# Two transformer layers of attention followed by expert-choice mixture of experts

A Trainium2 kernel in raw Bass, and a series of changes to it. Each change is traced through the code, then its result is given.

Each layer runs an attention part over eight batches and then `experts`, which applies a shared expert to 16 half-batch groups and 16 routed experts to gathered tokens. In the attention parts SP loads and stores x, DVE and Pool normalise it, PE transposes and multiplies, and ACT and DVE empty PSUM. The routing of batch i - 1 (second normalisation into `xn2`, transposes into `turn`, logits in `lg`, softmax) is interleaved with batch i, and batch 7 is routed after the loop. Within a block, cross-engine order comes from counting semaphores, many of whose awaited values grow with the batch or group index, such as `xn_stored`, `xn2_ready`, `out_added` and `logits_taken`.

## The inputs

The reference program's inputs, by name, type and shape:

~~~text
L0_attn_a_hidden_states: float32 [8, 1024, 256]
L0_attn_a_W_basis: float32 [64, 256]
L0_attn_a_W_v: float32 [256, 256]
L0_attn_a_b_v: float32 [256]
L0_attn_a_W_o: float32 [256, 256]
L0_attn_a_b_o: float32 [256]
L0_attn_b_Wq: float32 [256, 256]
L0_attn_b_bq: float32 [256]
L0_attn_b_Wk: float32 [256, 256]
L0_attn_b_bk: float32 [256]
L0_attn_b_Wv: float32 [256, 256]
L0_attn_b_bv: float32 [256]
L0_attn_b_Wo: float32 [256, 256]
L0_attn_b_bo: float32 [256]
L0_attn_b_nrope_freq: float32 [1]
L0_ffn_gate_w: float32 [16, 256]
L0_ffn_Wg: float32 [16, 512, 256]
L0_ffn_Wu: float32 [16, 512, 256]
L0_ffn_Wd: float32 [16, 256, 512]
L0_ffn_Ws_g: float32 [512, 256]
L0_ffn_Ws_u: float32 [512, 256]
L0_ffn_Ws_d: float32 [256, 512]
~~~

## The kernel

This version passes the check below. Parts that the changes do not touch are left out, as marked.

~~~python
from contextlib import ExitStack
import concourse.bass as bass
from concourse import mybir
from concourse.alu_op_type import AluOpType as ALU
ACT = mybir.ActivationFunctionType
AX = mybir.AxisListType
F32 = mybir.dt.float32
F32R = mybir.dt.float32r
BF16 = mybir.dt.bfloat16
U32 = mybir.dt.uint32
P = 128
B, S, D = 8, 1024, 256
T = S // P
KD = D // P
BANK = 512
HALVES = S // BANK
TH = BANK // P
E, F = 16, 512
CAP = S * 2 // E
EPS = 1e-5
class Ring:
    def __init__(self, sem, name, views, keys):
# ... lines 23 to 30 left out
    def view(self, key):
        return self.views[self.at[key] % self.n]
    def full(self, key):
        return self.full_of[self.at[key] % self.n]
    def emptied(self, key):
        return self.emptied_of[self.at[key] % self.n]
    def uses(self, key, i):
        return i * self.per + self.at[key] // self.n
def spread(row, *shape):
    return row.partition_broadcast(P)
def high(ap):
    return ap.bitcast(F32)
def three_products(pe, out, lhs, lhs_low, rhs, rhs_low, ks, last=True, first=True):
    n = 0
    total = 3 * len(ks)
# ... lines 46 to 50 left out
class Frame:
    def __init__(self, nc, ctx, tag, dram, x_in, x_out, xn_out, ident, gate, scores, one_norm=False):
        self.nc, self.x_in, self.x_out, self.xn_out = nc, x_in, x_out, xn_out
        self.ident, self.gate, self.scores = ident, gate, scores
        def sb(name, shape, dt=F32):
            return ctx.enter_context(nc.sbuf_tensor(f"{tag}_{name}", shape, dt))
        def sem(name):
            return ctx.enter_context(nc.semaphore(f"{tag}_{name}"))
# ... lines 59 to 66 left out
        self.rstd = sb("rstd", [P, T])
        self.minus_half = sb("minus_half", [P, T])
        self.one_norm = one_norm
        self.xn2 = self.xn if one_norm else sb("xn2", [P, T, D])
        self.stats2 = sb("stats2", [P, T, 6])
        self.mv2 = sb("mv2", [P, T, 2])
        self.rstd2 = sb("rstd2", [P, T])
        self.xn2t = sb("xn2t", [P, KD, P])
        self.logits = sb("logits", [P, T, E])
        self.shifted = sb("shifted", [P, T, E])
        self.expd = sb("expd", [P, T, E])
        self.peak = sb("peak", [P, T])
        self.total = sb("total", [P, T])
        self.share = sb("share", [P, T])
        self.x_loaded = sem("x_loaded")
        self.passed = sem("passed")
        self.const_loaded = sem("const_loaded")
        self.half_set = sem("half_set")
        self.stats_done = sem("stats_done")
        self.mv_done = sem("mv_done")
        self.var_done = sem("var_done")
        self.rstd_done = sem("rstd_done")
        self.xn_ready = sem("xn_ready")
        self.xb_ready = sem("xb_ready")
        self.xt_high_ready = sem("xt_high_ready")
        self.out_full = sem("out_full")
        self.out_added = sem("out_added")
        self.x1_stored = sem("x1_stored")
        self.xn_stored = sem("xn_stored")
        self.stats2_done = sem("stats2_done")
        self.mv2_done = sem("mv2_done")
        self.var2_done = sem("var2_done")
        self.rstd2_done = sem("rstd2_done")
        self.xn2_ready = sem("xn2_ready")
        self.turn_full = sem("turn_full")
        self.turned = sem("turned")
        self.logits_full = sem("logits_full")
        self.logits_taken = sem("logits_taken")
        self.peak_done = sem("peak_done")
        self.shifted_done = sem("shifted_done")
        self.exp_done = sem("exp_done")
        self.total_done = sem("total_done")
        self.share_done = sem("share_done")
        self.scores_done = sem("scores_done")
    def memory(self, psum_bank):
        self.out = psum_bank[:, 0:D]
        self.turn = psum_bank[:, D:2 * D].rearrange("p (k t) -> p k t", k=KD)
        self.lg = psum_bank[:, D:D + E]
    def sp_load(self, sp, i):
        sp.dma_start(self.x[:, bass.ds(i % 2, 1), :, :].rearrange("p a t d -> p (a t) d"),
                     self.x_in[bass.ds(i, 1)].rearrange("a (t p) d -> p (a t) d", p=P)).then_inc(self.x_loaded, 16)
    def sp_store_x1(self, sp, i):
        sp.wait_ge(self.out_added, T * (i + 1))
        sp.sem_inc(self.passed, 1)
        sp.dma_start(self.x_out[bass.ds(i, 1)].rearrange("a (t p) d -> p (a t) d", p=P),
                     self.x[:, bass.ds(i % 2, 1), :, :].rearrange("p a t d -> p (a t) d")).then_inc(self.x1_stored, 16)
    def sp_store_xn(self, sp, r):
        sp.wait_ge(self.xn2_ready, T * (r + 1))
        sp.sem_inc(self.passed, 1)
        sp.dma_start(self.xn_out[bass.ds(r, 1)].rearrange("a (t p) d -> p (a t) d", p=P),
                     self.xn2[:, :, :]).then_inc(self.xn_stored, 16)
    def sp_all(self, sp, more=lambda i: None):
        self.sp_load(sp, 0)
        sp.wait_ge(self.x_loaded, 16)
        self.sp_load(sp, 1)
        more(0)
        self.sp_store_x1(sp, 0)
        sp.wait_ge(self.x1_stored, 16)
        with sp.Fori(1, B - 1) as i:
            sp.wait_ge(self.stats2_done, T * i)
            sp.wait_ge(self.xn2_ready, T * i)
            sp.wait_ge(self.x_loaded, 16 * (i + 1))
            sp.sem_inc(self.passed, 1)
            self.sp_load(sp, i + 1)
            self.sp_store_xn(sp, i - 1)
            more(i)
            self.sp_store_x1(sp, i)
            sp.wait_ge(self.x1_stored, 16 * (i + 1))
            sp.sem_inc(self.passed, 1)
            sp.wait_ge(self.xn_stored, 16 * i)
            sp.sem_inc(self.passed, 1)
        self.sp_store_xn(sp, B - 2)
        more(B - 1)
        self.sp_store_x1(sp, B - 1)
        sp.wait_ge(self.xn_stored, 16 * (B - 1))
        self.sp_store_xn(sp, B - 1)
        sp.wait_ge(self.x1_stored, 16 * B)
        sp.wait_ge(self.xn_stored, 16 * B)
    def dve_stats(self, dve, i):
        dve.wait_ge(self.x_loaded, 16 * (i + 1))
        for t in range(T):
            dve.bn_stats(self.stats[:, t, :],
                         self.x[:, bass.ds(i % 2, 1), t, :]).then_inc(self.stats_done, 1)
        dve.wait_ge(self.stats_done, T * (i + 1))
        dve.sem_inc(self.passed, 1)
        for t in range(T):
            dve.bn_aggr(self.mv[:, t, :], self.stats[:, t, :]).then_inc(self.mv_done, 1)
    def pool_rstd(self, pool, i):
        pool.wait_ge(self.mv_done, T * (i + 1))
        pool.sem_inc(self.passed, 1)
        pool.tensor_scalar(self.rstd[:, :], self.mv[:, :, 1], EPS, None, ALU.add).then_inc(self.var_done, 1)
        pool.wait_ge(self.var_done, i + 1)
        pool.tensor_tensor(self.rstd[:, :], self.rstd[:, :], self.minus_half[:, :], ALU.pow)\
            .then_inc(self.rstd_done, 1)
    def dve_norm(self, dve, i):
        dve.wait_ge(self.rstd_done, i + 1)
        if self.one_norm and not isinstance(i, int):
            dve.wait_ge(self.xn_stored, 16 * (i - 1))
        for t in range(T):
            dve.tensor_scalar(self.xn[:, t, :], self.x[:, bass.ds(i % 2, 1), t, :],
                              self.mv[:, t, 0:1], self.rstd[:, t:t + 1],
                              ALU.subtract, ALU.mult).then_inc(self.xn_ready, 1)
    def pool_bias(self, pool, i):
        pool.wait_ge(self.xn_ready, T * (i + 1))
        for t in range(T):
            x = self.x[:, bass.ds(i % 2, 1), t, :]
            pool.tensor_tensor(x, x, self.bias_out[:, :].unsqueeze(1), ALU.add).then_inc(self.xb_ready, 1)
    def pe_turn(self, pe, ring, i):
        for h in range(HALVES):
            for k in range(KD):
                key = ("x", k, h)
                pe.wait_ge(ring.emptied(key), ring.uses(key, i))
                pe.wait_ge(self.xn_ready, T * i + TH * (h + 1))
                for t in range(TH):
                    ins = pe.transpose(ring.view(key)[:, t * P:(t + 1) * P],
                                       self.xn[:, TH * h + t, k * P:(k + 1) * P], self.ident[:, :])
                ins.then_inc(ring.full(key), 1)
    def act_turn(self, act, ring, i):
        for h in range(HALVES):
            for k in range(KD):
                key = ("x", k, h)
                act.wait_ge(ring.full(key), ring.uses(key, i) + 1)
                act.activation(self.xt_high[:, k, h * BANK:(h + 1) * BANK], ring.view(key), ACT.Copy)\
                    .then_inc(self.xt_high_ready, 1)
    def dve_turn(self, dve, ring, i):
        for h in range(HALVES):
            for k in range(KD):
# ... lines 204 to 209 left out
    def pe_wait_turned(self, pe, ring, i):
        for h in range(HALVES):
            for k in range(KD):
                key = ("x", k, h)
                pe.wait_ge(ring.emptied(key), ring.uses(key, i) + 1)
    def pe_out(self, pe, i, t, y, w):
        pe.wait_ge(self.out_added, T * i + t)
        for k in range(KD):
            ins = pe.matmul(self.out, y(k), w(k), start=(k == 0), stop=(k == KD - 1))
        ins.then_inc(self.out_full, 1)
    def dve_out(self, dve, i, t):
        dve.wait_ge(self.out_full, T * i + t + 1)
        dve.wait_ge(self.xb_ready, T * i + t + 1)
        x = self.x[:, bass.ds(i % 2, 1), t, :]
        dve.tensor_tensor(x, self.out.unsqueeze(1), x, ALU.add).then_inc(self.out_added, 1)
    def dve_stats2(self, dve, r):
        dve.wait_ge(self.out_added, T * (r + 1))
        for t in range(T):
            dve.bn_stats(self.stats2[:, t, :],
                         self.x[:, bass.ds(r % 2, 1), t, :]).then_inc(self.stats2_done, 1)
        dve.wait_ge(self.stats2_done, T * (r + 1))
        dve.sem_inc(self.passed, 1)
        for t in range(T):
            dve.bn_aggr(self.mv2[:, t, :], self.stats2[:, t, :]).then_inc(self.mv2_done, 1)
    def pool_rstd2(self, pool, r):
        pool.wait_ge(self.mv2_done, T * (r + 1))
        pool.sem_inc(self.passed, 1)
        pool.tensor_scalar(self.rstd2[:, :], self.mv2[:, :, 1], EPS, None, ALU.add).then_inc(self.var2_done, 1)
        pool.wait_ge(self.var2_done, r + 1)
        pool.tensor_tensor(self.rstd2[:, :], self.rstd2[:, :], self.minus_half[:, :], ALU.pow)\
            .then_inc(self.rstd2_done, 1)
    def dve_norm2(self, dve, r):
        dve.wait_ge(self.rstd2_done, r + 1)
        dve.wait_ge(self.xn_stored, 16 * r)
        for t in range(T):
            dve.tensor_scalar(self.xn2[:, t, :], self.x[:, bass.ds(r % 2, 1), t, :],
                              self.mv2[:, t, 0:1], self.rstd2[:, t:t + 1],
                              ALU.subtract, ALU.mult).then_inc(self.xn2_ready, 1)
    def pe_route_turn(self, pe, r, t):
        pe.wait_ge(self.xn2_ready, T * r + t + 1)
        pe.wait_ge(self.logits_taken, T * r + t)
        for k in range(KD):
            ins = pe.transpose(self.turn[:, k, :], self.xn2[:, t, k * P:(k + 1) * P], self.ident[:, :])
        ins.then_inc(self.turn_full, 1)
    def act_route_turn(self, act, r, t):
        act.wait_ge(self.turn_full, T * r + t + 1)
        act.activation(self.xn2t[:, :, :], self.turn, ACT.Copy).then_inc(self.turned, 1)
    def pe_route_logits(self, pe, r, t):
        pe.wait_ge(self.turned, T * r + t + 1)
        for k in range(KD):
            ins = pe.matmul(self.lg, self.xn2t[:, k, :], self.gate[:, k, :], start=(k == 0), stop=(k == KD - 1))
        ins.then_inc(self.logits_full, 1)
    def dve_route_logits(self, dve, r, t):
        dve.wait_ge(self.logits_full, T * r + t + 1)
        dve.tensor_copy(self.logits[:, t, :], self.lg).then_inc(self.logits_taken, 1)
    def dve_softmax(self, dve, r):
        dve.wait_ge(self.logits_taken, T * (r + 1))
        dve.tensor_reduce(self.peak[:, :], self.logits[:, :, :], AX.X, ALU.max).then_inc(self.peak_done, 1)
        dve.wait_ge(self.peak_done, r + 1)
        dve.tensor_tensor(self.shifted[:, :, :], self.logits[:, :, :],
                          self.peak[:, :].unsqueeze(2).to_broadcast([P, T, E]), ALU.subtract)\
            .then_inc(self.shifted_done, 1)
    def act_softmax(self, act, r):
        act.wait_ge(self.shifted_done, r + 1)
        act.activation(self.expd[:, :, :], self.shifted[:, :, :], ACT.Exp).then_inc(self.exp_done, 1)
    def dve_scores(self, dve, r):
        dve.wait_ge(self.exp_done, r + 1)
        dve.tensor_reduce(self.total[:, :], self.expd[:, :, :], AX.X, ALU.add).then_inc(self.total_done, 1)
        dve.wait_ge(self.total_done, r + 1)
        dve.reciprocal(self.share[:, :], self.total[:, :]).then_inc(self.share_done, 1)
# ... lines 280 to 284 left out
R = 64
def attention_a(nc, x_in, w_basis_t, w_v_t, b_v, w_o_t, b_o, x_out, xn_out, ident, mask, gate, scores):
    with ExitStack() as ctx:
# ... lines 288 to 306 left out
        def bank(name, n=1):
            return ctx.enter_context(nc.psum_tensor(f"a_bank_{name}", [P, n * BANK], F32))
# ... lines 309 to 312 left out
        STEPS = T + 4
        def blocks(q):
            return [range(j, min(j + 4, q + 1)) for j in range(0, q + 1, 4)]
# ... lines 316 to 340 left out
        def _(pool):
# ... lines 342 to 344 left out
            def batch(i, route):
                f.pool_rstd(pool, i)
                if route:
                    f.pool_rstd2(pool, i - 1)
                f.pool_bias(pool, i)
            batch(0, False)
            with pool.Fori(1, B) as i:
                batch(i, True)
            f.pool_rstd2(pool, B - 1)
        @block.scalar
        def _(act):
# ... lines 356 to 380 left out
            def y_turned(i, q):
                key = ("y", q)
                act.wait_ge(ring_t.full(key), ring_t.uses(key, i) + 1)
                act.activation(yt[:, q % 2, :, :], ring_t.view(key)[:, 0:D].rearrange("p (k t) -> p k t", t=P),
                               ACT.Copy).then_inc(ring_t.emptied(key), 1)
# ... lines 386 to 399 left out
            batch(0, False)
            with act.Fori(1, B) as i:
                batch(i, True)
            for t in range(T):
                f.act_route_turn(act, B - 1, t)
            f.act_softmax(act, B - 1)
        @block.tensor
        def _(pe):
# ... lines 408 to 430 left out
            def scores_of(i, q):
# ... lines 432 to 434 left out
                for c in range(0, n, BANK):
                    e = min(c + BANK, n)
                    out = ring_s.view(key)[:, c:e]
                    pe.matmul(out, lat_high[:, rows], lat_both[:, c:e], start=True, stop=False)
                    ins = pe.matmul(out, lat_low[:, rows], lat_both[:, c:e], start=False, stop=True)
                pe.matmul(ring_s.view(key)[:, q * P:n], mask[:, 0, :], mask[:, 1, :], start=False, stop=True,
                          skip_group_check=True).then_inc(ring_s.full(key), 1)
            def turn_prob(i, q):
                key = ("s", q)
# ... lines 444 to 472 left out
            def output(i, q):
                key = ("y", q)
                pe.wait_ge(ring_t.emptied(key), ring_t.uses(key, i) + 1)
                f.pe_out(pe, i, q, lambda k: yt[:, q % 2, k, :], lambda k: w_out[:, k, :])
            def batch(i, route):
                f.pe_turn(pe, ring_t, i)
                projections(i)
                for s in range(STEPS):
                    if s < T:
                        scores_of(i, s)
                    if 0 <= s - 4 < T:
                        if route:
                            pe.wait_ge(f.logits_taken, T * (i - 1) + min(s, T))
                        output(i, s - 4)
                    if 0 <= s - 1 < T:
# ... lines 488 to 497 left out
            batch(0, False)
            with pe.Fori(1, B) as i:
                batch(i, True)
            pe.wait_ge(f.out_added, T * B)
            for t in range(T):
# ... lines 503 to 505 left out
        def _(dve):
# ... lines 507 to 577 left out
            batch(0, False)
            with dve.Fori(1, B) as i:
                batch(i, True)
            f.dve_stats2(dve, B - 1)
            f.dve_norm2(dve, B - 1)
# ... lines 583 to 586 left out
GROUPS = B * HALVES
PIECES = 6
FB = F // P
ROUNDS = CAP // 8
def experts(nc, tag, sem, x_in, xn_in, wg_t, wu_t, wd_t, sg_t, su_t, sd_t, acc, ident, scores, batch_start):
    with ExitStack() as ctx:
        def sb(name, shape, dt=F32):
            return ctx.enter_context(nc.sbuf_tensor(f"{tag}_{name}", shape, dt))
        def bank(name):
            return ctx.enter_context(nc.psum_tensor(f"{tag}_bank_{name}", [P, BANK], F32))
# ... lines 597 to 620 left out
        o_bank = [bank(f"o{n}") for n in range(2)]
        passed = sem("passed")
        w_loaded, w_high_done, w_low_done = sem("w_loaded"), sem("w_high_done"), sem("w_low_done")
        tok_loaded = [sem(f"tok_loaded{n}") for n in range(2)]
        tok_gathered = [ctx.enter_context(nc.semaphore(f"{tag}_tok_gathered{n}")) for n in range(2)]
        res_loaded = [sem(f"res_loaded{n}") for n in range(2)]
        stored = [sem(f"stored{n}") for n in range(2)]
        scattered = [ctx.enter_context(nc.semaphore(f"{tag}_scattered{n}")) for n in range(2)]
# ... lines 629 to 644 left out
        def gate(w, k, f):
            return w[:, k, f * P:(f + 1) * P]
        def up(w, k, f):
            return w[:, KD + k, f * P:(f + 1) * P]
        def down(w, f):
            return w[:, 2 * KD + f // 2, (f % 2) * D:(f % 2 + 1) * D]
        block = ctx.enter_context(nc.Block())
        @block.sync
        def _(sp):
# ... lines 654 to 656 left out
            def group(rows, n):
                return rows[bass.ds(n, 1)].rearrange("a p t d -> p (a t) d")
            def weights(g, u, d):
                for m, w in ((0, g), (KD, u)):
                    sp.dma_start(raw[:, m:m + KD, :], w.rearrange("(k p) f -> p k f", p=P)).then_inc(w_loaded, 16)
                sp.dma_start(raw[:, 2 * KD:PIECES, :].rearrange("p k (c d) -> p (k c) d", d=D),
                             d.rearrange("(k p) d -> p k d", p=P)).then_inc(w_loaded, 16)
            def load_tok(n, p):
                sp.dma_start(tok[:, p, :, :], group(xn_rows, n)).then_inc(tok_loaded[p], 16)
            def load_res(n, p):
                sp.dma_start(res[:, p, :, :], group(x_rows, n)).then_inc(res_loaded[p], 16)
            def store(n, p, b):
                for c in range(2):
                    sp.wait_ge(o_taken[c], n + 1)
                sp.sem_inc(passed, 1)
                sp.dma_start(group(acc_rows, n), res[:, p, :, :]).then_inc(stored[p], 16)
                sp.wait_ge(stored[p], 16 * (b + 1))
                sp.sem_inc(passed, 1)
            def expert(e):
                sp.wait_ge(w_high_done, PIECES * (e + 1))
                sp.wait_ge(w_low_done, PIECES * (e + 1))
                sp.sem_inc(passed, 1)
                weights(wg_t[bass.ds(e, 1)].rearrange("a d f -> (a d) f"),
                        wu_t[bass.ds(e, 1)].rearrange("a d f -> (a d) f"),
                        wd_t[bass.ds(e, 1)].rearrange("a f d -> (a f) d"))
# ... lines 682 to 686 left out
            expert(0)
            with sp.Fori(1, B) as b:
                for p in range(2):
                    for k in range(KD):
                        sp.wait_ge(turn_full[k], 2 * b + p - 1)
                        sp.sem_inc(passed, 1)
                    sp.wait_ge(tok_loaded[p], 16 * b)
                    sp.sem_inc(passed, 1)
                    load_tok(2 * b + p, p)
                    store(2 * b + p - 2, p, b - 1)
                    load_res(2 * b + p, p)
            for p in range(2):
                store(GROUPS - 2 + p, p, B - 1)
            with sp.Fori(1, E) as e:
                expert(e)
        @block.gpsimd
        def _(pool):
            def piece_low(count, slot, piece):
                pool.wait_ge(w_high_done, count)
                pool.tensor_tensor(w_low[slot][:, piece, :], raw[:, piece, :], high(w_high[slot][:, piece, :]),
                                   ALU.subtract).then_inc(w_low_done, 1)
            def gather(n, e, p):
                for k in range(KD):
                    pool.wait_ge(turn_full[k], n - 1)
                pool.sem_inc(passed, 1)
                pool.tensor_copy(take_from[:, p, :].unsqueeze(2), token[:, TH * p:TH * p + TH, bass.ds(e, 1)])\
                    .then_inc(take_set[p], 1)
                pool.wait_ge(take_set[p], e + 1)
                pool.sem_inc(passed, 1)
                for t in range(TH):
                    pool.indirect_dma_start(
# ... lines 718 to 720 left out
            def scatter(n, e, p):
                for c in range(2):
                    pool.wait_ge(o_taken[c], n + 1)
                pool.sem_inc(passed, 1)
                pool.tensor_copy(add_to[:, p, :].unsqueeze(2), token[:, TH * p:TH * p + TH, bass.ds(e, 1)])\
                    .then_inc(add_set[p], 1)
                pool.wait_ge(add_set[p], e + 1)
                pool.sem_inc(passed, 1)
                for t in range(TH):
                    pool.indirect_dma_start(
# ... lines 731 to 738 left out
            for p in range(2):
                pool.wait_ge(stored[p], 16 * B)
            def step(q, j, prepare):
                n, e, p = GROUPS + 4 * q + j, 2 * q + j // 2, j % 2
                if prepare or j < 2:
                    gather(n + 2, e + 1, p)
                    for piece in range(3 * p, 3 * p + 3):
                        piece_low(PIECES * (e + 2) + piece + 1, j // 2, piece)
                scatter(n, e, p)
            with pool.Fori(0, E // 2 - 1) as q:
                for j in range(4):
                    step(q, j, True)
            for j in range(4):
                step(E // 2 - 1, j, False)
            for p in range(2):
                pool.wait_ge(scattered[p], 16 * TH * E)
        @block.scalar
        def _(act):
            def piece_high(w, slot, piece):
                act.wait_ge(w_loaded, 48 * (w + 1))
                act.activation(w_high[slot][:, piece, :], raw[:, piece, :], ACT.Copy).then_inc(w_high_done, 1)
            def token_high(n, p):
                for k in range(KD):
                    act.wait_ge(turn_full[k], n + 1)
                    act.activation(xt_high[:, p, k, :], t_bank[k][:, :], ACT.Copy).then_inc(xt_high_done, 1)
            def gelu(n, f):
                act.wait_ge(g_full[f % 2], 2 * n + f // 2 + 1)
                act.wait_ge(h_done[f % 2], 2 * n + f // 2)
                act.activation(act_out[:, f % 2, :], g_bank[f % 2][:, :], ACT.Gelu).then_inc(gelu_done[f % 2], 1)
            def hidden_high(n, p, f):
                act.wait_ge(h_done[f % 2], 2 * n + f // 2 + 1)
                act.activation(h_high[:, p, f, :], h[:, f % 2, :], ACT.Copy).then_inc(h_high_done, 1)
            def step(n, p, turn, split=None):
                gelu(n, 0)
                gelu(n, 1)
                hidden_high(n, p, 0)
                if turn:
                    token_high(n + 1, 1 - p)
                gelu(n, 2)
                hidden_high(n, p, 1)
                gelu(n, 3)
                hidden_high(n, p, 2)
                if split is not None:
                    w, slot = split
                    for piece in range(3 * p, 3 * p + 3):
                        piece_high(w, slot, piece)
                hidden_high(n, p, 3)
            for piece in range(PIECES):
                piece_high(0, 0, piece)
            token_high(0, 0)
            for piece in range(PIECES):
                piece_high(1, 1, piece)
            with act.Fori(0, B) as b:
                for p in range(2):
                    step(2 * b + p, p, True)
            with act.Fori(0, E // 2 - 1) as q:
                for j in range(4):
                    step(GROUPS + 4 * q + j, j % 2, True, (2 * q + j // 2 + 2, j // 2))
            for j in range(4):
                q = E // 2 - 1
                step(GROUPS + 4 * q + j, j % 2, j < 3, (2 * q + 2, 0) if j < 2 else None)
        @block.tensor
        def _(pe):
            for t in range(T):
                ins = pe.transpose(o_bank[t // TH][:, (t % TH) * P:(t % TH + 1) * P],
                                   scores[:, t, :, :].rearrange("p b e -> p (b e)"), ident[:, :])
            ins.then_inc(by_expert_full, 1)
            def turn(n, p, loaded, value):
                pe.wait_ge(loaded[p], value)
                for k in range(KD):
                    pe.wait_ge(turned[k], n)
                    for t in range(TH):
                        ins = pe.transpose(t_bank[k][:, t * P:(t + 1) * P], tok[:, p, t, k * P:(k + 1) * P],
                                           ident[:, :])
                    ins.then_inc(turn_full[k], 1)
            def hidden(n, p, slot, f):
                for banks, full, read, part in ((g_bank, g_full, gelu_done, gate), (u_bank, u_full, h_done, up)):
                    pe.wait_ge(read[f % 2], 2 * n + f // 2)
                    three_products(pe, banks[f % 2][:, :],
                                   lambda k: part(w_high[slot], k, f), lambda k: part(w_low[slot], k, f),
                                   lambda k: xt_high[:, p, k, :], lambda k: xt_low[:, p, k, :],
                                   range(KD)).then_inc(full[f % 2], 1)
            def output(n, p, slot):
                pe.wait_ge(h_low_done, FB * (n + 1))
                for c in range(2):
# ... lines 824 to 830 left out
                    ins.then_inc(o_full[c], 1)
            def step(n, p, slot, before, after):
                for k in range(KD):
                    pe.wait_ge(turned[k], n + 1)
                hidden(n, p, slot, 0)
                if before is not None:
                    output(n - 1, 1 - p, before)
                hidden(n, p, slot, 1)
                if after is not None:
                    turn(n + 1, 1 - p, *after)
                hidden(n, p, slot, 2)
                hidden(n, p, slot, 3)
            def shared(b, p, first=False, last=False):
                after = (tok_gathered, 16 * TH) if last else (tok_loaded, 16 * (b + p + 1))
                step(2 * b + p, p, 0, None if first else 0, after)
            turn(0, 0, tok_loaded, 16)
            pe.wait_ge(w_low_done, PIECES)
            pe.wait_ge(by_expert_done, 2)
            shared(0, 0, first=True)
            shared(0, 1)
            with pe.Fori(1, B - 2) as b:
                for p in range(2):
                    shared(b, p)
# ... lines 854 to 860 left out
            shared(B - 1, 0)
            shared(B - 1, 1, last=True)
            def routed(q, j, last=False):
                n, e, p = GROUPS + 4 * q + j, 2 * q + j // 2, j % 2
                if p == 0:
                    pe.wait_ge(w_low_done, PIECES * (e + 2))
                after = None if last else (tok_gathered, 16 * TH * (e + 1 + p))
                step(n, p, 1 - j // 2, (0, 1, 1, 0)[j], after)
            with pe.Fori(0, E // 2 - 1) as q:
                for j in range(4):
                    routed(q, j)
# ... lines 872 to 875 left out
        def _(dve):
# ... lines 877 to 880 left out
            def token_low(n, p):
                for k in range(KD):
                    dve.wait_ge(xt_high_done, KD * n + k + 1)
                    dve.tensor_tensor(xt_low[:, p, k, :], t_bank[k][:, :], high(xt_high[:, p, k, :]),
                                      ALU.subtract).then_inc(turned[k], 1)
            def hidden(n, f):
                dve.wait_ge(gelu_done[f % 2], 2 * n + f // 2 + 1)
                dve.wait_ge(u_full[f % 2], 2 * n + f // 2 + 1)
                if not (isinstance(n, int) and FB * n + f < 2):
                    dve.wait_ge(h_low_done, FB * n + f - 1)
                dve.tensor_tensor(h[:, f % 2, :], u_bank[f % 2][:, :], act_out[:, f % 2, :], ALU.mult)\
                    .then_inc(h_done[f % 2], 1)
            def hidden_low(n, p, f):
                dve.wait_ge(h_high_done, FB * n + f + 1)
                dve.tensor_tensor(h_low[:, p, f, :], h[:, f % 2, :], high(h_high[:, p, f, :]), ALU.subtract)\
                    .then_inc(h_low_done, 1)
            def add_residual(n, p, b):
                dve.wait_ge(res_loaded[p], 16 * (b + 1))
                for c in range(2):
                    dve.wait_ge(o_full[c], n + 1)
                    rows = res[:, p, 2 * c:2 * c + 2, :]
                    dve.tensor_tensor(rows, o_bank[c][:, :].rearrange("p (t d) -> p t d", d=D), rows, ALU.add)\
                        .then_inc(o_taken[c], 1)
# ... lines 904 to 912 left out
            def largest(r):
                dve.wait_ge(replaced, r)
                dve.sem_inc(passed, 1)
                dve.max(top8[:, :], by_expert[:, :]).then_inc(max_done, 1)
            def places(r):
                dve.wait_ge(max_done, r + 1)
                dve.sem_inc(passed, 1)
                dve.max_index(at8[:, :], top8[:, :], by_expert[:, :]).then_inc(at_done, 1)
            def take(r):
                dve.wait_ge(at_done, r + 1)
                dve.sem_inc(passed, 1)
                dve.match_replace(by_expert[:, :], top8[:, :], by_expert[:, :], -1.0).then_inc(replaced, 1)
                dve.tensor_copy(top[:, bass.ds(8 * r, 8)], top8[:, :]).then_inc(kept, 1)
                dve.tensor_copy(at[:, bass.ds(8 * r, 8)], at8[:, :]).then_inc(kept, 1)
                dve.wait_ge(kept, 2 * r + 2)
            def step(n, p, finish, turn=True, rounds=()):
                hidden(n, 0)
                if finish is not None:
                    finish[0](n - 1, 1 - p, finish[1])
                if rounds:
                    largest(rounds[0])
                hidden(n, 1)
                hidden_low(n, p, 0)
                if turn:
                    token_low(n + 1, 1 - p)
                if rounds:
                    places(rounds[0])
                hidden(n, 2)
                hidden_low(n, p, 1)
                if rounds:
                    take(rounds[0])
                hidden(n, 3)
                hidden_low(n, p, 2)
                hidden_low(n, p, 3)
                for r in rounds[1:]:
                    largest(r)
                    places(r)
                    take(r)
            def shared(b, p, rounds=(), first=False):
                step(2 * b + p, p, None if first else (add_residual, b - 1 + p), rounds=rounds)
            dve.wait_ge(start_loaded, 16)
            token_low(0, 0)
            shared(0, 0, (0,), first=True)
            shared(0, 1, (1, 2))
            with dve.Fori(1, ROUNDS // 3) as b:
                shared(b, 0, (3 * b,))
                shared(b, 1, (3 * b + 1, 3 * b + 2))
# ... lines 960 to 970 left out
            def routed(q, j, first=False, last=False):
                n, e, p = GROUPS + 4 * q + j, 2 * q + j // 2, j % 2
                finish = (add_residual, B - 1) if first else (weigh, e - 1 + p)
                step(n, p, finish, turn=not last)
            for j in range(4):
                routed(0, j, first=j == 0)
            with dve.Fori(1, E // 2 - 1) as q:
                for j in range(4):
                    routed(q, j)
# ... lines 980 to 982 left out
H, HD = 4, 64
HALF = HD // 2
Q4 = HALF // 2
BASE_MIN, BASE_SPAN = 8300.0, 3400.0
PI = 3.1415925
def attention_b(nc, x_in, w_q, w_k, w_v, b_q, b_k, b_v, w_o, b_o, freq, position, exponent,
                x_out, xn_out, ident, gate, scores):
    with ExitStack() as ctx:
        f = Frame(nc, ctx, "b", None, x_in, x_out, xn_out, ident, gate, scores, one_norm=True)
        sb, sem = f.sb, f.sem
        QK = 2 * H * HD
# ... lines 994 to 1004 left out
        UNITS, STEPS_U = 4, 8
        G = UNITS * STEPS_U
        LAST = G + 15
# ... lines 1008 to 1018 left out
        def bank(name, n=1):
            return ctx.enter_context(nc.psum_tensor(f"b_bank_{name}", [P, n * BANK], F32))
# ... lines 1021 to 1024 left out
        def step_of(g):
            u = g // STEPS_U
            return u, u // 2, u % 2, (g % STEPS_U) // TH, g % TH
        def turns_prob(g):
            return g - 1 if 0 <= g - 1 < G else None
        def sums_values(g):
            return g - 9 if 0 <= g - 9 < G else None
        def turns_back(g):
            return (g - 17) // STEPS_U if g >= 17 and (g - 17) % STEPS_U == 0 and g - 17 < G else None
        def turns_forth(g):
            return (g - 18) // STEPS_U if g >= 18 and (g - 18) % STEPS_U == 0 and g - 18 < G else None
        def outputs(g):
            for c in range(HALVES):
                at = STEPS_U * (2 * c + 1) + 19
                if at <= g < at + TH:
                    return TH * c + g - at
            return None
        def route_turns(g):
            return g // 3 if g % 3 == 0 and g < 3 * T else None
        def route_logits(g):
            return g // 3 if g % 3 == 1 and g < 3 * T else None
# ... lines 1046 to 1093 left out
        LOADS = 11 * 16
        @block.gpsimd
        def _(pool):
# ... lines 1097 to 1106 left out
                def table(a):
                    return a[:, TH * c:TH * (c + 1), :].unsqueeze(2).to_broadcast([P, TH, 2 * H, Q4])
# ... lines 1109 to 1118 left out
            def batch(i, route):
                f.pool_rstd(pool, i)
                if route:
                    f.pool_rstd2(pool, i - 1)
                for c in range(HALVES):
                    rope(i, c)
                f.pool_bias(pool, i)
            batch(0, False)
            with pool.Fori(1, B) as i:
                batch(i, True)
            f.pool_rstd2(pool, B - 1)
        @block.scalar
        def _(act):
# ... lines 1132 to 1162 left out
            def take_sum(i, u):
                act.wait_ge(y_full, UNITS * i + u + 1)
                act.activation(y_sum[:, :], y_bank[:, :], ACT.Copy).then_inc(y_emptied, 1)
            def forth(i, u):
                key = ("forth", u)
                act.wait_ge(ring_t.full(key), ring_t.uses(key, i) + 1)
                act.activation(yt[:, u % 2, :], ring_t.view(key), ACT.Copy).then_inc(ring_t.emptied(key), 1)
# ... lines 1170 to 1185 left out
            batch(0, False)
            with act.Fori(1, B) as i:
                batch(i, True)
            for t in range(T):
                f.act_route_turn(act, B - 1, t)
            f.act_softmax(act, B - 1)
        @block.tensor
        def _(pe):
# ... lines 1194 to 1219 left out
            def scores_of(i, g):
# ... lines 1221 to 1224 left out
                for m in range(0, S, BANK):
                    out = ring_s.view(key)[:, m:m + BANK]
                    pe.matmul(out, q_high[:, h, rows], k_both[:, h, m:m + BANK], start=True, stop=False)
                    ins = pe.matmul(out, q_low[:, h, rows], k_both[:, h, m:m + BANK], start=False, stop=True)
                ins.then_inc(ring_s.full(key), 1)
            def turn_prob(i, g):
# ... lines 1231 to 1267 left out
            def output(i, t):
                key = ("forth", 2 * (t // TH) + 1)
                pe.wait_ge(ring_t.emptied(key), ring_t.uses(key, i) + 1)
                cols = slice((t % TH) * P, (t % TH + 1) * P)
                f.pe_out(pe, i, t, lambda k: yt[:, k, cols], lambda k: w_out[:, k, :])
            def batch(i, route):
# ... lines 1274 to 1276 left out
                for g in range(LAST):
                    if g < G:
                        scores_of(i, g)
                    if outputs(g) is not None:
                        if route:
                            pe.wait_ge(f.logits_taken, T * i)
                        output(i, outputs(g))
                    if sums_values(g) is not None:
# ... lines 1285 to 1296 left out
            batch(0, False)
            with pe.Fori(1, B) as i:
                batch(i, True)
            pe.wait_ge(f.out_added, T * B)
            for t in range(T):
# ... lines 1302 to 1304 left out
        def _(dve):
# ... lines 1306 to 1363 left out
            def prob_turned(i, g):
                u, _, _, hh, t = step_of(g)
                key = ("p", g, 1)
                dve.wait_ge(ring_t.full(key), ring_t.uses(key, i) + 1)
                dve.tensor_copy(prob_t[u % 2][hh][:, 4:8, t * P:(t + 1) * P],
                                ring_t.view(key).rearrange("p (j t) -> p j t", t=P)).then_inc(ring_t.emptied(key), 1)
# ... lines 1370 to 1406 left out
            batch(0, False)
            with dve.Fori(1, B) as i:
                batch(i, True)
            f.dve_stats2(dve, B - 1)
            f.dve_norm2(dve, B - 1)
# ... lines 1412 to 1415 left out
def two_layers(nc, x, basis_t, w_va_t, b_va, w_oa_t, b_oa, w_q, w_k, w_v, b_q, b_k, b_v, w_o, b_o, freq,
               gate_t, wg_t, wu_t, wd_t, sg_t, su_t, sd_t, identity, causal, batch_start, position, exponent, out):
    def scratch(name, rows):
        return nc.dram_tensor(name, [rows, D], F32).ap()
    def batches(a):
        return a.rearrange("(b s) d -> b s d", s=S)
    x1, xn1, x2 = scratch("x1", B * S), scratch("xn1", B * S), scratch("x2", B * S)
    x3, xn3 = scratch("x3", B * S), scratch("xn3", B * S)
    with ExitStack() as ctx:
        ident = ctx.enter_context(nc.sbuf_tensor("ident", [P, P], F32))
        gate = ctx.enter_context(nc.sbuf_tensor("gate", [P, KD, E], F32))
        scores = ctx.enter_context(nc.sbuf_tensor("scores", [P, T, B, E], F32))
        const_loaded = ctx.enter_context(nc.semaphore("const_loaded"))
        with nc.Block() as block:
            @block.sync
            def _(sp):
                sp.dma_start(ident[:, :], identity).then_inc(const_loaded, 16)
                sp.dma_start(gate[:, :, :], gate_t.rearrange("(k p) e -> p k e", p=P)).then_inc(const_loaded, 16)
                sp.wait_ge(const_loaded, 32)
        with ExitStack() as causal_ctx:
            mask = causal_ctx.enter_context(nc.sbuf_tensor("mask", [P, 2, P], BF16))
            mask_loaded = causal_ctx.enter_context(nc.semaphore("mask_loaded"))
            with nc.Block() as block:
                @block.sync
                def _(sp):
                    sp.dma_start(mask[:, :, :], causal).then_inc(mask_loaded, 16)
                    sp.wait_ge(mask_loaded, 16)
# ... lines 1443 to 1445 left out
        def sem(name):
            if name not in of_experts:
                of_experts[name] = ctx.enter_context(nc.semaphore(f"f_{name}"))
            return of_experts[name]
        experts(nc, "f1", sem, batches(x1), xn1, wg_t, wu_t, wd_t, sg_t, su_t, sd_t, x2, ident, scores, batch_start)
        attention_b(nc, batches(x2), w_q, w_k, w_v, b_q, b_k, b_v, w_o, b_o, freq, position, exponent,
                    batches(x3), batches(xn3), ident, gate, scores)
        with nc.Block() as block:
            @block.gpsimd
            def _(pool):
                for s in of_experts.values():
                    pool.sem_clear(s)
        experts(nc, "f2", sem, batches(x3), xn3, wg_t, wu_t, wd_t, sg_t, su_t, sd_t,
                out.rearrange("b s d -> (b s) d"), ident, scores, batch_start)
_TURNED = ["L0_attn_a_W_basis", "L0_attn_a_W_v", "L0_attn_a_b_v", "L0_attn_a_W_o", "L0_attn_a_b_o",
# ... lines 1461 to 1463 left out
def kernel(**inputs):
# ... lines 1465 to 1471 left out
    def give(name, a):
        a = _np.ascontiguousarray(a)
        arrays[f"in_{name}"] = a
        args.append(nc.dram_tensor(f"in_{name}", a.shape, _mybir.dt.from_np(a.dtype), kind="ExternalInput").ap())
# ... lines 1476 to 1487 left out
    give("exponent", _np.tile((-_np.arange(Q4) / Q4).astype(_np.float32), (P, 1)))
    args.append(nc.dram_tensor("out", (B, S, D), F32, kind="ExternalOutput").ap())
# ... lines 1490 to 1493 left out
~~~

## The check

Each version is built for the chip and then run in the instruction-level simulator with its race detector on. The run must end, and the outputs must be finite and agree with the reference within bounds. A version can fail by a data race (a PSUM bank conflict among them), a semaphore race, a deadlock, NaN or inf, wrong values, a read of memory that it has not written, or a refusal by the build. The simulator fills memory that was never written with NaN and refuses most reads of bytes that still belong to an earlier tile.

## Change 1, to the kernel above

~~~diff
--- before.py
+++ after.py
@@ -93,6 +93,7 @@
         self.out_added = sem("out_added")
         self.x1_stored = sem("x1_stored")
         self.xn_stored = sem("xn_stored")
+        self.xn2_free = sem("xn2_free")
         self.stats2_done = sem("stats2_done")
         self.mv2_done = sem("mv2_done")
         self.var2_done = sem("var2_done")
@@ -126,6 +127,7 @@
         sp.dma_start(self.xn_out[bass.ds(r, 1)].rearrange("a (t p) d -> p (a t) d", p=P),
                      self.xn2[:, :, :]).then_inc(self.xn_stored, 16)
     def sp_all(self, sp, more=lambda i: None):
+        sp.sem_inc(self.xn2_free, 1)
         self.sp_load(sp, 0)
         sp.wait_ge(self.x_loaded, 16)
         self.sp_load(sp, 1)
@@ -144,11 +146,12 @@
             sp.wait_ge(self.x1_stored, 16 * (i + 1))
             sp.sem_inc(self.passed, 1)
             sp.wait_ge(self.xn_stored, 16 * i)
-            sp.sem_inc(self.passed, 1)
+            sp.sem_inc(self.xn2_free, 1)
         self.sp_store_xn(sp, B - 2)
         more(B - 1)
         self.sp_store_x1(sp, B - 1)
         sp.wait_ge(self.xn_stored, 16 * (B - 1))
+        sp.sem_inc(self.xn2_free, 1)
         self.sp_store_xn(sp, B - 1)
         sp.wait_ge(self.x1_stored, 16 * B)
         sp.wait_ge(self.xn_stored, 16 * B)
@@ -171,7 +174,7 @@
     def dve_norm(self, dve, i):
         dve.wait_ge(self.rstd_done, i + 1)
         if self.one_norm and not isinstance(i, int):
-            dve.wait_ge(self.xn_stored, 16 * (i - 1))
+            dve.wait_ge(self.xn2_free, i)
         for t in range(T):
             dve.tensor_scalar(self.xn[:, t, :], self.x[:, bass.ds(i % 2, 1), t, :],
                               self.mv[:, t, 0:1], self.rstd[:, t:t + 1],
@@ -240,14 +243,15 @@
             .then_inc(self.rstd2_done, 1)
     def dve_norm2(self, dve, r):
         dve.wait_ge(self.rstd2_done, r + 1)
-        dve.wait_ge(self.xn_stored, 16 * r)
+        dve.wait_ge(self.xn2_free, r + 1)
         for t in range(T):
             dve.tensor_scalar(self.xn2[:, t, :], self.x[:, bass.ds(r % 2, 1), t, :],
                               self.mv2[:, t, 0:1], self.rstd2[:, t:t + 1],
                               ALU.subtract, ALU.mult).then_inc(self.xn2_ready, 1)
     def pe_route_turn(self, pe, r, t):
         pe.wait_ge(self.xn2_ready, T * r + t + 1)
-        pe.wait_ge(self.logits_taken, T * r + t)
+        if t > 0:
+            pe.wait_ge(self.logits_taken, T * r + t)
         for k in range(KD):
             ins = pe.transpose(self.turn[:, k, :], self.xn2[:, t, k * P:(k + 1) * P], self.ident[:, :])
         ins.then_inc(self.turn_full, 1)
@@ -788,7 +792,9 @@
             token_high(0, 0)
             for piece in range(PIECES):
                 piece_high(1, 1, piece)
-            with act.Fori(0, B) as b:
+            for p in range(2):
+                step(p, p, True)
+            with act.Fori(1, B) as b:
                 for p in range(2):
                     step(2 * b + p, p, True)
             with act.Fori(0, E // 2 - 1) as q:
~~~

The change makes dve_norm and dve_norm2 wait on xn2_free, incremented by SP, instead of xn_stored, drops pe_route_turn's logits_taken wait at t = 0, and peels one scalar loop iteration in experts. Two things are to be checked: whether each awaited xn2_free count is reached, and only after the matching xn2 store lands, and whether each batch's first write to turn follows the previous batch's last read of lg.

`sp_all` adds 1 to `xn2_free` before its first load, 1 in each trip i = 1 to 6 behind `sp.wait_ge(self.xn_stored, 16 * i)`, and 1 behind `sp.wait_ge(self.xn_stored, 16 * (B - 1))`: 8 in all. SP waits out each xn2 store before it issues the next, so count r + 1 means that stores 0 to r - 1 have landed. `dve_norm2(r)` asks for r + 1, at most 8, and `dve_norm(i)`, in the loop of the `one_norm` frame, for i, at most 7. Trip i needs `out_added` at T * (i + 1), which `dve_stats2(i)` awaits ahead of `dve_norm2(i)`. Every count arrives, behind its store.

`turn` and `lg` both start at column `D` of one bank. For r ≥ 1, `pe_route_turn(r, 0)` waits for `xn2_ready` at T * r + 1, which leads back through `rstd2_done`, `mv2_done` and `out_added` at T * (r + 1) to PE's `output(r, T - 1)`. PE passed `logits_taken` at T * r before it: `T * (i - 1) + min(s, T)` at s = 11, or `T * i`. The last copy of `lg` is earlier.

ACT still runs groups 0 to 15 once each.

Verdict: it passes the check.

Result: the version passed the check.

## Change 2, on top of change 1

~~~diff
--- before.py
+++ after.py
@@ -243,7 +243,7 @@
             .then_inc(self.rstd2_done, 1)
     def dve_norm2(self, dve, r):
         dve.wait_ge(self.rstd2_done, r + 1)
-        dve.wait_ge(self.xn2_free, r + 1)
+        dve.wait_ge(self.xn_stored, 16 * r)
         for t in range(T):
             dve.tensor_scalar(self.xn2[:, t, :], self.x[:, bass.ds(r % 2, 1), t, :],
                               self.mv2[:, t, 0:1], self.rstd2[:, t:t + 1],
~~~

The change makes dve_norm2 wait for xn_stored to reach 16 * r, where it waited for xn2_free to reach r + 1. Two things are to be checked: whether xn_stored at 16 * r means that every earlier store has finished reading xn2 before dve_norm2 overwrites it, and whether that count is reached without SP needing the xn2_ready increments that dve_norm2 has yet to make.

`sp_store_xn(sp, i - 1)` is issued in trip i, and the trip ends behind `sp.wait_ge(self.xn_stored, 16 * i)`; after the loop, 16 * (B - 1) is awaited between stores 6 and 7. One xn2 store is in flight at a time. The Trainium skill's DMA page says that only the full 16 means the data has landed and that counts mix when two transfers in flight share a semaphore; here they do not mix. At 16 * r, stores 0 to r - 1 have finished with `xn2`, and store r waits for `xn2_ready` at T * (r + 1), made by this very call. PE's reads of batch r - 1 are over too: `rstd2_done` stands behind `out_added` at T * (r + 1), and, for r ≥ 1, PE's last output of batch r waits for `logits_taken` at T * r.

Store r - 1, the last one counted, waits for `xn2_ready` and, inside the loop, `stats2_done` at T * r, both made by batches before r. For r = 0 the count is 0; for r = 7 it is 112, from seven stores that need 56 increments. None of the eight increments of `dve_norm2(r)` is needed.

Verdict: it passes the check.

Result: the version passed the check.

## Change 3, on top of change 1

~~~diff
--- before.py
+++ after.py
@@ -174,7 +174,7 @@
     def dve_norm(self, dve, i):
         dve.wait_ge(self.rstd_done, i + 1)
         if self.one_norm and not isinstance(i, int):
-            dve.wait_ge(self.xn2_free, i)
+            dve.wait_ge(self.xn_stored, 16 * (i - 1))
         for t in range(T):
             dve.tensor_scalar(self.xn[:, t, :], self.x[:, bass.ds(i % 2, 1), t, :],
                               self.mv[:, t, 0:1], self.rstd[:, t:t + 1],
~~~

The change makes dve_norm, in loop iterations of the one_norm frame, wait for xn_stored to reach 16 * (i - 1) instead of xn2_free to reach i. Two things are to be checked: whether that count covers every store still reading the buffer shared by xn and xn2 when dve_norm writes it, and whether SP can issue those stores before dve_norm(i) runs.

With `one_norm`, `self.xn2 = self.xn if one_norm` gives one buffer, so `dve_norm(i)` writes bytes that xn2 stores read. In the version it starts from, `xn2_free` reaches i, for i ≥ 2, in SP's trip i - 1, directly behind `sp.wait_ge(self.xn_stored, 16 * i)`, which in that trip is 16 * (i - 1). The new line names that count itself. SP awaits each xn2 store before the next, so the count means that stores 0 to i - 2 have landed. The old wait also implied that the x1 store of batch i - 1 was over, but that store reads `x`, which `dve_norm` only reads. The xn2 stores covered are the same.

Store i - 2 is issued in trip i - 1 behind `stats2_done` and `xn2_ready` at T * (i - 1) and `x_loaded` at 16 * i. `dve_norm(i)` increments only `xn_ready`, which feeds none of these. For i = 1 the count is 0; for i = 7 it is 96, six stores needing 48 `xn2_ready` increments. Since `xn2_free` rose only after this count, the new wait opens no later than the old one.

Verdict: it passes the check.

Result: the version passed the check.

## Change 4, on top of change 1

~~~diff
--- before.py
+++ after.py
@@ -250,8 +250,7 @@
                               ALU.subtract, ALU.mult).then_inc(self.xn2_ready, 1)
     def pe_route_turn(self, pe, r, t):
         pe.wait_ge(self.xn2_ready, T * r + t + 1)
-        if t > 0:
-            pe.wait_ge(self.logits_taken, T * r + t)
+        pe.wait_ge(self.logits_taken, T * r + t)
         for k in range(KD):
             ins = pe.transpose(self.turn[:, k, :], self.xn2[:, t, k * P:(k + 1) * P], self.ident[:, :])
         ins.then_inc(self.turn_full, 1)
~~~

The change makes pe_route_turn wait on logits_taken for every t, including t = 0, where the wait was skipped. Two things are to be checked: whether DVE can bring logits_taken to T * r without needing anything PE issues after that wait, and whether the writes to turn at t = 0 are ordered after the previous batch's last read of lg in the same bank.

`dve_route_logits` adds 1 to `logits_taken` per tile, T = 8 per batch, so T * r is made by tile 7 of batch r - 1. That copy waits for `logits_full` at T * r, from PE's `pe_route_logits`, behind `turned` from ACT and `turn_full` from PE, all of batch r - 1. PE has also met this count before: in batch r it waits for `T * (i - 1) + min(s, T)`, which is T * r from s = 8 on, or for `T * i`, ahead of `output(r, T - 1)`. The `xn2_ready` wait above the new line depends on that output through `out_added` at T * (r + 1). So the count is already there; for r = 0 it is 0.

`lg` is columns 256 to 271 and `turn` columns 256 to 511 of one bank, so the first transpose overwrites what DVE read. The increment sits on the `tensor_copy` itself, and the Trainium skill's PSUM page says that an increment attached to an engine instruction fires on its completion. At T * r the last read of `lg` is over, and both transposes stand behind the wait.

Verdict: it passes the check.

Result: the version passed the check.
